# A change to a kernel

A Trainium2 kernel in Tile for eight cores. Each change is traced through the code before it is run; then its result is given, and at the end why.

## The inputs

From the reference program:

~~~python
kernel_name = 'mk_prb_d1_jaxref_r4_2a484f'
_drawn_inputs = setup_float32
def setup_float32(seed: int=0):
    np.random.seed(seed)
    _w = jnp.asarray
    def _L0_attn_setup():
        import jax, jax.numpy as jnp
        import numpy as np
        N_HEADS = 16
        D_MODEL = 256
        SEQ_LEN = 512
        BATCH = 4
        key = jax.random.key(0)
        k1, k2, k3 = jax.random.split(key, 3)
        std = 1.0 / np.sqrt(D_MODEL)
        x = jax.random.normal(k1, (BATCH, SEQ_LEN, D_MODEL), dtype=jnp.float32)
        w_qkv = std * jax.random.normal(k2, (D_MODEL, 3 * D_MODEL), dtype=jnp.float32)
        w_o = std * jax.random.normal(k3, (D_MODEL, D_MODEL), dtype=jnp.float32)
        return {'x': x, 'w_qkv': w_qkv, 'w_o': w_o}
    _L0_attn_in = _L0_attn_setup()
    def _L0_ffn_setup():
        import jax, jax.numpy as jnp
        import numpy as np
        B, T, C, E, K, CAP, H = (8, 512, 256, 8, 2, 1024, 1024)
        key = jax.random.key(0)
        ks = jax.random.split(key, 6)
        s = 0.02
        return {'x': jax.random.normal(ks[0], (B, T, C), jnp.float32), 'rw1': s * jax.random.normal(ks[1], (C, H), jnp.float32), 'rb1': jnp.zeros((H,), jnp.float32), 'rw2': s * jax.random.normal(ks[2], (H, E), jnp.float32), 'rb2': jnp.zeros((E,), jnp.float32), 'ew1': s * jax.random.normal(ks[3], (E, C, H), jnp.float32), 'eb1': jnp.zeros((E, H), jnp.float32), 'ew2': s * jax.random.normal(ks[4], (E, H, C), jnp.float32), 'eb2': jnp.zeros((E, C), jnp.float32)}
    _L0_ffn_in = _L0_ffn_setup()
    _d = {'L0_attn_x': _L0_attn_in['x'], 'L0_attn_w_qkv': _L0_attn_in['w_qkv'], 'L0_attn_w_o': _L0_attn_in['w_o'], 'L0_ffn_rw1': _L0_ffn_in['rw1'], 'L0_ffn_rb1': _L0_ffn_in['rb1'], 'L0_ffn_rw2': _L0_ffn_in['rw2'], 'L0_ffn_rb2': _L0_ffn_in['rb2'], 'L0_ffn_ew1': _L0_ffn_in['ew1'], 'L0_ffn_eb1': _L0_ffn_in['eb1'], 'L0_ffn_ew2': _L0_ffn_in['ew2'], 'L0_ffn_eb2': _L0_ffn_in['eb2']}
    _x0 = _d['L0_attn_x']
    _d['L0_attn_x'] = jax.random.normal(jax.random.fold_in(jax.random.key(0), 1), (8, 1024, 256), dtype=_x0.dtype)
    del _x0
    return _d
def setup_float32(seed=0):
    import zlib
    import numpy as np
    out = dict(_drawn_inputs(seed))
    spreads = {'L0_ffn_rb1': (0.0, 0.1),
     'L0_ffn_rb2': (0.0, 0.1),
     'L0_ffn_eb1': (0.0, 0.423),
     'L0_ffn_eb2': (0.0, 0.1)}
    factors = {}
    for name, (base, spread) in spreads.items():
        noise = np.random.default_rng([zlib.crc32(name.encode()), seed]).standard_normal(out[name].shape)
        drawn = base * np.exp(spread * noise) if base else spread * noise
        out[name] = jnp.asarray(drawn.astype(out[name].dtype))
    for name, factor in factors.items():
        out[name] = (out[name] * factor).astype(out[name].dtype)
    return out
def setup_inputs():
    return {k: jnp.asarray(v).astype(jnp.bfloat16) for k, v in setup_float32(0).items()}
~~~

## The kernel

This version passes the check below.

~~~python
import contextlib
import concourse.bass as bass
import concourse.tile as tile
from concourse import mybir
from concourse.masks import make_identity
from concourse.libnrt import PhysicalAddress
from concourse.replica_groups import get_dma_mask_from_physical, logical_to_physical_core_id
F32 = mybir.dt.float32
BF = mybir.dt.bfloat16
I32 = mybir.dt.int32
U32 = mybir.dt.uint32
ALU = mybir.AluOpType
ACTF = mybir.ActivationFunctionType
AX = mybir.AxisListType
GROUPS = [list(range(8))]
def input_shard_spec():
    ax = ("core_a", "core_b", "hbm")
    return {
        "L0_attn_x": (ax, None, None),
        "L0_ffn_ew1": (ax, None, None),
        "L0_ffn_eb1": (ax, None),
        "L0_ffn_ew2": (ax, None, None),
        "L0_ffn_eb2": (ax, None),
    }
def kernel(tc, ins, outs):
    nc = tc.nc
    out = outs[0]
    x = ins["L0_attn_x"]
    wqkv = ins["L0_attn_w_qkv"]
    wo = ins["L0_attn_w_o"]
    rw1, rb1, rw2, rb2 = (ins["L0_ffn_" + k] for k in ("rw1", "rb1", "rw2", "rb2"))
    ew1, eb1, ew2, eb2 = (ins["L0_ffn_" + k] for k in ("ew1", "eb1", "ew2", "eb2"))
    with contextlib.ExitStack() as st:
        cp = st.enter_context(tc.tile_pool(name="cp", bufs=1))
        wk = st.enter_context(tc.tile_pool(name="wk", bufs=2))
        ptp = st.enter_context(tc.tile_pool(name="ptp", bufs=6))
        dp = st.enter_context(tc.tile_pool(name="dp", bufs=1, space=bass.MemoryType.DRAM))
        ps_r = st.enter_context(tc.psum_pool(name="ps_r", bufs=7))
        ps_o = st.enter_context(tc.psum_pool(name="ps_o", bufs=1))
        st.enter_context(tc.manual_schedule(engines={mybir.EngineType.PE}))
        def bank(shape, dtype=F32):
            return ps_r.tile(shape, dtype, name="bk", tag="r")
        def heat(t, n):
            for _ in range(n):
                nc.tensor.matmul(t[:], lhsT=ones[:], rhs=ones512[:], start=True, stop=True)
        nc.scalar.preload_act_table_set("natural_log_exp_and_others")
        x8 = cp.tile([128, 8, 256], BF, name="x8")
        xsrc = x[:, :, :].rearrange("o (t p) c -> p (o t) c", p=128)
        nc.sync.dma_start(out=x8[:, 0:4, :], in_=xsrc[:, 0:4, :])
        nc.scalar.dma_start(out=x8[:, 4:8, :], in_=xsrc[:, 4:8, :])
        wqkv_s = cp.tile([128, 2, 768], BF, name="wqkv_s")
        nc.sync.dma_start(out=wqkv_s[:], in_=wqkv[:, :].rearrange("(c p) n -> p c n", p=128))
        rw1_s = cp.tile([128, 2, 1024], BF, name="rw1_s")
        nc.sync.dma_start(out=rw1_s[:], in_=rw1[:, :].rearrange("(c p) n -> p c n", p=128))
        rb1_b = cp.tile([128, 8], BF, name="rb1_b")
        nc.sync.dma_start(out=rb1_b[:], in_=rb1[:].rearrange("(p k) -> p k", k=8))
        rw2_s = cp.tile([128, 8, 8], BF, name="rw2_s")
        nc.sync.dma_start(out=rw2_s[:], in_=rw2[:, :].rearrange("(p k) e -> p k e", k=8))
        rb2_b = cp.tile([128, 8], BF, name="rb2_b")
        nc.sync.dma_start(out=rb2_b[:], in_=rb2[:].rearrange("(o e) -> o e", o=1).to_broadcast([128, 8]))
        eb1_b = cp.tile([128, 8], BF, name="eb1_b")
        nc.sync.dma_start(out=eb1_b[:], in_=eb1[:, :].rearrange("o (p k) -> p (o k)", k=8))
        eb2_b = cp.tile([128, 256], BF, name="eb2_b")
        nc.sync.dma_start(out=eb2_b[:], in_=eb2[:, :].to_broadcast([128, 256]))
        ew1_s = cp.tile([128, 2, 1024], BF, name="ew1_s")
        nc.sync.dma_start(out=ew1_s[:], in_=ew1[:, :, :].rearrange("o (c p) n -> p (o c) n", p=128))
        ew2_s = cp.tile([128, 8, 256], BF, name="ew2_s")
        nc.sync.dma_start(out=ew2_s[:], in_=ew2[:, :, :].rearrange("o (p k) c -> p (o k) c", k=8))
        wo_s = cp.tile([128, 2, 256], BF, name="wo_s")
        nc.sync.dma_start(out=wo_s[:], in_=wo[:, :].rearrange("(c p) n -> p c n", p=128))
        pid = nc.partition_id()
        eps = cp.tile([128, 1], F32, name="eps")
        nc.vector.memset(eps[:], 1e-5)
        ident = cp.tile([128, 128], BF, name="ident")
        make_identity(nc, ident[:])
        V = cp.tile([128, 8, 16, 17], BF, name="V")
        nc.vector.memset(V[:, :, :, 16:17], 1.0)
        ones512 = cp.tile([128, 512], BF, name="ones512")
        nc.vector.memset(ones512[:], 1.0)
        ones = ones512[:, 0:128]
        mk65 = cp.tile([128, 65], BF, name="mk65")
        nc.vector.memset(mk65[:], 0.0)
        rmask = cp.tile([128, 8, 64], F32, name="rmask")
        nc.vector.memset(rmask[:], 1.0)
        nc.vector.memset(rmask[:, :, 0:1], 0.0)
        own = cp.tile([128, 1], F32, name="own")
        nc.vector.tensor_copy(out=own[:], in_=rmask[:, bass.ds(pid, 1), 0])
        eb1_f = cp.tile([128, 8], F32, name="eb1_f")
        tri_le = cp.tile([128, 128], BF, name="tri_le")
        nc.gpsimd.affine_select(out=tri_le[:], in_=ones[:], pattern=[[1, 128]], base=0, channel_multiplier=-1,
                                compare_op=ALU.is_ge, fill=0.0)
        tri_gt = cp.tile([128, 128], BF, name="tri_gt")
        nc.gpsimd.affine_select(out=tri_gt[:], in_=ones[:], pattern=[[-1, 128]], base=-1, channel_multiplier=1,
                                compare_op=ALU.is_ge, fill=0.0)
        umat = cp.tile([128, 128], BF, name="umat")
        nc.gpsimd.memset(umat[:], -1.0)
        nc.gpsimd.affine_select(out=umat[:], in_=umat[:], pattern=[[-1, 128]], base=0, channel_multiplier=1,
                                compare_op=ALU.is_ge, fill=0.0)
        emap = cp.tile([128, 8, 8], F32, name="emap")
        nc.gpsimd.iota(emap[:], pattern=[[0, 8], [-1, 8]], base=8, channel_multiplier=0, allow_small_or_imprecise_dtypes=True)
        eoff = cp.tile([128, 8, 8], F32, name="eoff")
        nc.gpsimd.iota(eoff[:], pattern=[[1024, 8], [0, 8]], base=0, channel_multiplier=0, allow_small_or_imprecise_dtypes=True)
        iota_s = cp.tile([64, 1024], F32, name="iota_s")
        nc.gpsimd.iota(iota_s[:], pattern=[[1, 1024]], base=0, channel_multiplier=0, allow_small_or_imprecise_dtypes=True)
        scol = cp.tile([128, 8], F32, name="scol")
        nc.gpsimd.iota(scol[:], pattern=[[128, 8]], base=0, channel_multiplier=1, allow_small_or_imprecise_dtypes=True)
        gi = cp.tile([64, 1], I32, name="gi")
        nc.gpsimd.iota(gi[:], pattern=[[0, 1]], base=0, channel_multiplier=1)
        gm = cp.tile([64, 1], I32, name="gm")
        nc.vector.tensor_single_scalar(out=gm[:], in_=gi[:], scalar=7, op=ALU.bitwise_and)
        rt = cp.tile([64, 2], BF, name="rt")
        nc.vector.tensor_scalar(out=rt[:, 0:1], in0=gm[:], scalar1=0.0, scalar2=None, op0=ALU.is_equal)
        nc.vector.tensor_scalar(out=rt[:, 1:2], in0=rt[:, 0:1], scalar1=-8.0, scalar2=1.0, op0=ALU.mult, op1=ALU.add)
        nc.vector.memset(rt[0:1, :], 0.0)
        w4 = wqkv_s[:].rearrange("p c (h k) -> p c h k", k=48)
        wq_s = cp.tile([128, 2, 16, 32], BF, name="wq_s")
        nc.gpsimd.tensor_copy(out=wq_s[:], in_=w4[:, :, :, 0:32])
        wk_s = cp.tile([128, 2, 16, 32], BF, name="wk_s")
        wk_copy = nc.gpsimd.tensor_copy(out=wk_s[:], in_=w4[:, :, :, 16:48])
        def evac(on_act, o, i):
            if on_act:
                nc.scalar.copy(out=o, in_=i)
            else:
                nc.vector.tensor_copy(out=o, in_=i)
        xn = cp.tile([128, 8, 256], BF, name="xn")
        xnT = cp.tile([128, 2, 1024], BF, name="xnT")
        mvs, rss = {}, {}
        def ln_stats(h):
            stats = wk.tile([128, 4, 6], F32, name="stats")
            mvs[h] = wk.tile([128, 4, 2], F32, name="mv")
            for t in range(4):
                nc.vector.bn_stats(out=stats[:, t, :], in_=x8[:, 4 * h + t, :])
            for t in range(4):
                nc.vector.bn_aggr(out=mvs[h][:, t, :], in_=stats[:, t, :])
        def ln_rstd(h):
            rss[h] = wk.tile([128, 4], F32, name="rs")
            nc.scalar.activation(out=rss[h][:], in_=mvs[h][:, :, 1], func=ACTF.Ln, bias=eps[:])
            nc.scalar.activation(out=rss[h][:], in_=rss[h][:], func=ACTF.Exp, scale=-0.5)
        def ln_apply(h):
            for t in range(4):
                nc.vector.tensor_scalar(out=xn[:, 4 * h + t, :], in0=x8[:, 4 * h + t, :], scalar1=mvs[h][:, t, 0:1],
                                        scalar2=rss[h][:, t:t + 1], op0=ALU.subtract, op1=ALU.mult)
        def xn_transpose(h):
            pts = [bank([128, 512], BF) for _ in range(2)]
            for c in range(2):
                for t in range(4):
                    nc.tensor.transpose(pts[c][:, t * 128:(t + 1) * 128], xn[:, 4 * h + t, c * 128:(c + 1) * 128], ident[:])
            return pts
        def xn_evac(h, pts):
            for c in range(2):
                evac(c == 0, xnT[:, c, 512 * h:512 * h + 512], pts[c][:])
        warm = bank([128, 512])
        heat(warm, 12)
        with tc.manual_schedule(engines={mybir.EngineType.DVE, mybir.EngineType.Activation}):
            ln_stats(0)
            ln_rstd(0)
            ln_apply(0)
            pts0 = xn_transpose(0)
            ln_stats(1)
            xn_evac(0, pts0)
            ln_rstd(1)
            ln_apply(1)
        xn_all = dp.tile([8192, 256], BF, name="xn_all")
        with tc.collective(replica_groups=GROUPS, shared_outs=[xn_all[:]], sems=1, stream="x") as cc:
            (recv,) = cc.sems
            inc = cc.remote_dma_broadcast_einops(xn_all[:].rearrange("(r p c) f -> p r (c f)", r=8, p=128),
                                                 xn[:].rearrange("p c f -> p (c f)"), remote_sem=recv,
                                                 repeat="R p f -> S p R f")
            cc.wait_inc(recv, inc, acquire=[xn_all[:]])
        QK = [cp.tile([128, 1024], BF, name=f"QK{g}") for g in range(4)]
        KV = [cp.tile([128, 1024], BF, name=f"KV{g}") for g in range(4)]
        def proj(g, hh, which, on_act=False):
            dst, w = ((QK, wq_s), (KV, wk_s))[which]
            pp = bank([128, 512])
            for c in range(2):
                nc.tensor.matmul(pp[:], lhsT=w[:, c, 4 * g:4 * g + 4, :].rearrange("p h k -> p (h k)"),
                                 rhs=xnT[:, c, 512 * hh:512 * hh + 512], start=c == 0, stop=c == 1)
            evac(on_act, dst[g][:, 512 * hh:512 * hh + 512], pp[:])
            if hh:
                for a in range(4):
                    nc.sync.dma_start(out=KV[g][32 * a:32 * a + 16, 512:1024], in_=QK[g][32 * a + 16:32 * a + 32, 512:1024])
        def vproj(t2, on_act=False):
            pv_ = bank([128, 2, 256])
            for i in range(2):
                t = 2 * t2 + i
                for c in range(2):
                    nc.tensor.matmul(pv_[:, i, :], lhsT=xnT[:, c, t * 128:(t + 1) * 128],
                                     rhs=w4[:, c, :, 32:48], start=c == 0, stop=c == 1)
            evac(on_act, V[:, 2 * t2:2 * t2 + 2, :, 0:16], pv_[:].rearrange("p t (h d) -> p t h d", d=16))
        big = cp.tile([128, 16384], BF, name="big")
        rhT = big[:, 0:8192].rearrange("p (k n) -> p k n", k=8)
        hT = big[:, 8192:16384].rearrange("p (k n) -> p k n", k=8)
        allfin = big[:].rearrange("p (t r c) -> p t r c", t=4, r=8)
        def ffn1(w, b, src, dst, hh, k, on_act=False):
            w_v = w[:].rearrange("p c (m k) -> p c k m", k=8)
            pp = bank([128, 512])
            for c in range(2):
                nc.tensor.matmul(pp[:], lhsT=w_v[:, c, k, :], rhs=src[:, c, 512 * hh:512 * hh + 512],
                                 start=c == 0, stop=c == 1)
            if on_act:
                return nc.scalar.activation(out=dst[:, k, 512 * hh:512 * hh + 512], in_=pp[:], func=ACTF.Relu, bias=eb1_f[:, k:k + 1])
            return nc.vector.tensor_scalar(out=dst[:, k, 512 * hh:512 * hh + 512], in0=pp[:], scalar1=b[:, k:k + 1],
                                           scalar2=0.0, op0=ALU.add, op1=ALU.max)
        L = cp.tile([128, 8, 8], F32, name="L")
        def logits(t):
            pl = bank([128, 512])
            heat(pl, 1 if t > 3 else 0)
            pl = pl[:, 0:8]
            for k in range(8):
                nc.tensor.matmul(pl, lhsT=rhT[:, k, t * 128:(t + 1) * 128], rhs=rw2_s[:, k, :], start=k == 0, stop=k == 7)
            nc.vector.tensor_tensor(out=L[:, t, :], in0=pl, in1=rb2_b[:], op=ALU.add)
        oh = cp.tile([128, 2, 8, 8], F32, name="oh")
        mine = cp.tile([128, 8, 8], BF, name="mine")
        every = cp.tile([128, 8, 64], BF, name="every")
        ev = every[:].rearrange("p r (e t) -> p e r t", e=8)
        pg = cp.tile([128, 2, 8], F32, name="pg")
        def route():
            def pick(src, i):
                m = cp.tile([128, 8], F32, name=f"m{i}")
                nc.vector.tensor_reduce(out=m[:], in_=src[:], axis=AX.X, op=ALU.max)
                k = cp.tile([128, 8, 8], F32, name=f"k{i}")
                nc.vector.tensor_tensor(out=k[:], in0=src[:], in1=m[:].unsqueeze(2).to_broadcast([128, 8, 8]), op=ALU.is_equal)
                nc.vector.tensor_tensor(out=k[:], in0=k[:], in1=emap[:], op=ALU.mult)
                km = cp.tile([128, 8], F32, name=f"km{i}")
                nc.vector.tensor_reduce(out=km[:], in_=k[:], axis=AX.X, op=ALU.max)
                nc.vector.tensor_tensor(out=oh[:, i], in0=k[:], in1=km[:].unsqueeze(2).to_broadcast([128, 8, 8]), op=ALU.is_equal)
                return m
            m1 = pick(L, 0)
            L2 = cp.tile([128, 8, 8], F32, name="L2")
            nc.vector.scalar_tensor_tensor(out=L2[:], in0=oh[:, 0], scalar=-1e30, in1=L[:], op0=ALU.mult, op1=ALU.add)
            m2 = pick(L2, 1)
            T["routed"] = nc.vector.tensor_tensor(out=mine[:].rearrange("p e t -> p t e"), in0=oh[:, 0], in1=oh[:, 1], op=ALU.add)
            with tc.collective(replica_groups=GROUPS, shared_outs=[every[:]], sems=1) as cc:
                (recv,) = cc.sems
                inc = cc.remote_dma_broadcast_einops(every[:], mine[:].rearrange("p e t -> p (e t)"), remote_sem=recv,
                                                     repeat="R p f -> S p R f")
                cc.wait_inc(recv, inc, acquire=[every[:]])
            ew = cp.tile([128, 8], F32, name="ew")
            nc.vector.tensor_tensor(out=ew[:], in0=m2[:], in1=m1[:], op=ALU.subtract)
            nc.scalar.activation(out=ew[:], in_=ew[:], func=ACTF.Exp)
            nc.vector.tensor_scalar(out=pg[:, 0, :], in0=ew[:], scalar1=1.0, scalar2=None, op0=ALU.add)
            nc.vector.reciprocal(out=pg[:, 0, :], in_=pg[:, 0, :])
            nc.vector.tensor_tensor(out=pg[:, 1, :], in0=pg[:, 0, :], in1=ew[:], op=ALU.mult)
        def expert_slots():
            nc.vector.tensor_copy(out=mk65[:, 1:65].rearrange("p (r t) -> p r t", t=8),
                                  in_=ev[:, bass.ds(pid, 1), :, :].rearrange("p o r t -> p (o r) t"))
            ex = cp.tile([128, 64], BF, name="ex")
            nc.vector.tensor_tensor_scan(out=ex[:], data0=ones[:, 0:64], data1=mk65[:, 0:64], initial=0.0,
                                         op0=ALU.mult, op1=ALU.add)
            pc = bank([128, 512])
            heat(pc, 2)
            pc = pc[0:64, 0:130]
            nc.tensor.matmul(pc[:, 0:128], lhsT=mk65[:, 1:65], rhs=tri_le[:], start=True, stop=False)
            nc.tensor.matmul(pc[:, 0:128], lhsT=mk65[:, 0:64], rhs=tri_gt[:], start=False, stop=True)
            nc.tensor.matmul(pc[:, 128:129], lhsT=ex[:], rhs=ones[:, 0:1], start=True, stop=True)
            tp = cp.tile([64, 1], F32, name="tp")
            nc.vector.tensor_copy(out=tp[:], in_=pc[:, 128:129])
            dC = cp.tile([64, 128], BF, name="dC")
            nc.vector.tensor_copy(out=dC[:], in_=pc[:, 0:128])
            S = cp.tile([64, 1024], BF, name="S")
            for h in range(2):
                step_s = nc.vector.tensor_scalar(out=S[:, 512 * h:512 * h + 512], in0=iota_s[:, 512 * h:512 * h + 512], scalar1=tp[:],
                                        scalar2=None, op0=ALU.is_ge)
            with tc.issue_after(step_s.ins):
                guard_max(0)
            yield 3
            pr = bank([128, 8, 2])
            for hi in range(8):
                nc.tensor.matmul(pr[:, hi, :], lhsT=S[:, hi * 128:hi * 128 + 128], rhs=rt[:], start=True, stop=True)
            cnt = cp.tile([128, 8], F32, name="cnt")
            rowb = cp.tile([128, 8], F32, name="rowb")
            nc.vector.tensor_copy(out=rowb[:], in_=pr[:, :, 1])
            nc.vector.scalar_tensor_tensor(out=rowb[:], in0=pr[:, :, 0], scalar=1024.0, in1=rowb[:], op0=ALU.mult, op1=ALU.add)
            idx = [cp.tile([128, 4], U32, name=f"idx{h}") for h in range(2)]
            for h in range(2):
                pgc = bank([128, 4, 128])
                for i in range(4):
                    hi = 4 * h + i
                    nc.tensor.matmul(pgc[:, i, :], lhsT=S[:, hi * 128:hi * 128 + 128], rhs=dC[:], start=True, stop=True)
                for i in range(4):
                    hi = 4 * h + i
                    junk = wk.tile([128, 128], BF, name="junk")
                    nc.vector.tensor_scalar(out=junk[:], in0=pgc[:, i, :], scalar1=scol[:, hi:hi + 1], scalar2=0.0,
                                            op0=ALU.is_le, op1=ALU.add, accum_out=cnt[:, hi:hi + 1])
                hs = slice(4 * h, 4 * h + 4)
                idf = wk.tile([128, 4], F32, name="idf")
                nc.vector.scalar_tensor_tensor(out=idf[:], in0=cnt[:, hs], scalar=8.0, in1=rowb[:, hs], op0=ALU.mult, op1=ALU.add)
                T["idx_ins"] = nc.vector.tensor_scalar(out=idx[h][:], in0=idf[:], scalar1=8191.0, scalar2=None, op0=ALU.min)
                for i in range(4):
                    nc.gpsimd.indirect_dma_start(out=xg[:, 4 * h + i, :], out_offset=None, in_=xn_all[:],
                                                 in_offset=bass.IndirectOffsetOnAxis(ap=idx[h][:, i:i + 1], axis=0))
                yield 1.5
        def owner_slots():
            pa = bank([128, 512])
            nc.tensor.matmul(pa[:], lhsT=ones[:], rhs=ev, start=True, stop=True)
            pb = bank([128, 8, 8])
            nc.tensor.matmul(pb[:].rearrange("p e t -> p (e t)"), lhsT=umat[:], rhs=mine[:].rearrange("p e t -> p (e t)"),
                             start=True, stop=True)
            incl = cp.tile([128, 8, 64], F32, name="incl")
            nc.vector.tensor_tensor_scan(out=incl[:].rearrange("p e t -> p (e t)"), data0=rmask[:].rearrange("p e t -> p (e t)"),
                                         data1=pa[:], initial=0.0, op0=ALU.mult, op1=ALU.add)
            posO = cp.tile([128, 8, 8], F32, name="posO")
            nc.vector.tensor_tensor(out=posO[:], in0=incl[:, :, bass.ds(pid * 8, 8)], in1=pb[:], op=ALU.add)
            keep = cp.tile([128, 8, 8], F32, name="keep")
            nc.vector.tensor_scalar(out=keep[:], in0=posO[:], scalar1=1024.0, scalar2=None, op0=ALU.is_lt)
            pq = cp.tile([128, 8, 8], F32, name="pq")
            nc.vector.tensor_scalar(out=pq[:], in0=posO[:], scalar1=1023.0, scalar2=None, op0=ALU.min)
            nc.vector.tensor_tensor(out=pq[:], in0=pq[:], in1=eoff[:], op=ALU.add)
            tmp = cp.tile([128, 2, 8, 8], F32, name="tmp")
            nc.vector.tensor_tensor(out=tmp[:], in0=oh[:], in1=pq[:].rearrange("p e t -> p t e").unsqueeze(1).to_broadcast([128, 2, 8, 8]), op=ALU.mult)
            s = cp.tile([128, 2, 8], F32, name="s")
            nc.vector.tensor_reduce(out=s[:], in_=tmp[:], axis=AX.X, op=ALU.add)
            tmp2 = cp.tile([128, 2, 8, 8], F32, name="tmp2")
            nc.vector.tensor_tensor(out=tmp2[:], in0=oh[:], in1=keep[:].rearrange("p e t -> p t e").unsqueeze(1).to_broadcast([128, 2, 8, 8]), op=ALU.mult)
            w = cp.tile([128, 2, 8], F32, name="w")
            nc.vector.tensor_reduce(out=w[:], in_=tmp2[:], axis=AX.X, op=ALU.add)
            nc.vector.tensor_tensor(out=w[:], in0=w[:], in1=pg[:], op=ALU.mult)
            si = cp.tile([128, 2, 8], I32, name="si")
            nc.vector.tensor_copy(out=si[:], in_=s[:])
            parts = []
            for i, (sh1, op1, msk, op2) in enumerate((
                    (0x300, ALU.bitwise_and, 3, ALU.logical_shift_left),
                    (0x1C00, ALU.bitwise_and, 2, ALU.arith_shift_right),
                    (0x7F, ALU.bitwise_and, 1, ALU.logical_shift_left),
                    (7, ALU.arith_shift_right, 1, ALU.bitwise_and))):
                q = cp.tile([128, 2, 8], I32, name=f"q{i}")
                nc.vector.tensor_scalar(out=q[:], in0=si[:], scalar1=sh1, scalar2=msk, op0=op1, op1=op2)
                parts.append(q)
            rows = cp.tile([128, 2, 8], I32, name="rows")
            nc.vector.tensor_tensor(out=parts[0][:], in0=parts[0][:], in1=parts[1][:], op=ALU.bitwise_or)
            nc.vector.tensor_tensor(out=parts[2][:], in0=parts[2][:], in1=parts[3][:], op=ALU.bitwise_or)
            T["rows_ins"] = nc.vector.tensor_tensor(out=rows[:], in0=parts[0][:], in1=parts[2][:], op=ALU.bitwise_or)
            T["rows"], T["w"] = rows, w
        def weight_diag(t):
            for k in range(2):
                gs.tensor_scalar(out=dg[:, k, t, :], in0=ident[:], scalar1=T["w"][:, k, t:t + 1], scalar2=1.0, op0=ALU.mult, op1=ALU.mult)
        eo = cp.tile([128, 8, 256], BF, name="eo")
        eo_all = dp.tile([8192, 256], BF, name="eo_all")
        eo_v = eo_all[:].rearrange("(q r p c) f -> q p r (c f)", q=4, r=8, p=128)
        xg = cp.tile([128, 8, 256], BF, name="xg")
        xgT = cp.tile([128, 2, 1024], BF, name="xgT")
        gk = cp.tile([128, 8, 2, 256], BF, name="gk")
        dg = cp.tile([128, 2, 8, 128], BF, name="dg")
        fin = cp.tile([128, 8, 256], BF, name="fin")
        atq = cp.tile([128, 8, 256], BF, name="atq")
        ov = out[:, :, :].rearrange("b (t p) c -> p t b c", p=128)
        T = {}
        def xg_transpose(hh):
            for c in range(2):
                pt = bank([128, 512], BF)
                for t in range(4):
                    nc.tensor.transpose(pt[:, t * 128:(t + 1) * 128], xg[:, 4 * hh + t, c * 128:(c + 1) * 128], ident[:])
                nc.vector.tensor_copy(out=xgT[:, c, 512 * hh:512 * hh + 512], in_=pt[:])
        def ffn2(c2, cc):
            pe2 = bank([128, 2, 256])
            for i in range(2):
                c = 2 * c2 + i
                if i:
                    yield 1.5
                for k in range(8):
                    nc.tensor.matmul(pe2[:, i, :], lhsT=hT[:, k, c * 128:(c + 1) * 128], rhs=ew2_s[:, k, :],
                                     start=k == 0, stop=k == 7)
            nc.vector.tensor_tensor(out=eo[:, 2 * c2:2 * c2 + 2, :], in0=pe2[:],
                                    in1=eb2_b[:].unsqueeze(1).to_broadcast([128, 2, 256]), op=ALU.add)
            T["eo_inc"] = cc.remote_dma_broadcast_einops(eo_v[c2], eo[:, 2 * c2:2 * c2 + 2, :].rearrange("p c f -> p (c f)"),
                                                         remote_sem=cc.sems[c2], repeat="R p f -> S p R f")
            yield 1.5
        PIECES = [(0, 2), (2, 2), (4, 2), (6, 1), (7, 1)]
        def combine_moe(n):
            t0, nt = PIECES[n]
            pw = bank([128, nt, 256])
            for i in range(nt):
                for k in range(2):
                    nc.tensor.matmul(pw[:, i, :], lhsT=dg[:, k, t0 + i, :], rhs=gk[:, t0 + i, k, :],
                                     start=i == 0 and k == 0, stop=False)
            return pw
        def combine(n, cc, pw=None):
            t0, nt = PIECES[n]
            if t0 < 7:
                merge(t0, t0 + nt, 0, 256)
            atT = wk.tile([128, 2, nt * 128], BF, name="atT")
            pt = bank([128, 2, nt * 128], BF)
            for i in range(nt):
                for c in range(2):
                    nc.tensor.transpose(pt[:, c, i * 128:(i + 1) * 128], atq[:, t0 + i, c * 128:(c + 1) * 128], ident[:])
            nc.vector.tensor_copy(out=atT[:], in_=pt[:])
            pw = pw or combine_moe(n)
            for i in range(nt):
                for c in range(2):
                    nc.tensor.matmul(pw[:, i, :], lhsT=atT[:, c, i * 128:i * 128 + 128], rhs=wo_s[:, c, :],
                                     start=False, stop=i == nt - 1 and c == 1)
            nc.vector.tensor_tensor(out=fin[:, t0:t0 + nt, :], in0=pw[:], in1=x8[:, t0:t0 + nt, :], op=ALU.add)
            slot = allfin[:, t0 // 2, :, 256 * (t0 % 2):256 * (t0 % 2) + 256 * nt]
            for arm in tc.SwitchCoreId([mybir.EngineType.Pool]):
                rank = arm.logical % 8
                base = arm.logical - rank
                phys = [logical_to_physical_core_id(base + r, arm.node_id_4) for r in range(8)]
                masks = [get_dma_mask_from_physical(phys[r], phys[0]) for r in range(8)]
                if rank == 0:
                    if n == 0:
                        cc.wait_entry_barrier(synchronizes=[big[:]])
                    cc.wait_inc(cc.sems[n], sum(bin(m_).count("1") for m_ in masks[1:]), acquire=[slot])
                else:
                    pa = PhysicalAddress.from_phys(phys[0], node_id=arm.node_id_4)
                    cc.remote_dma(slot[:, rank], fin[:, t0:t0 + nt, :].rearrange("p t c -> p (t c)"),
                                  remote_sem=cc.sems[n], pid=pa.pnc, routing_id=pa.rid, dma_engine_mask=masks[rank])
            for t in range(t0, t0 + nt):
                nc.sync.dma_start(out=ov[:, t, 0], in_=fin[:, t, :])
                nc.sync.dma_start(out=ov[:, t, 1:8], in_=slot[:, 1:8, (t - t0) * 256:(t - t0) * 256 + 256])
        with tc.issue_after(wk_copy.ins):
            nc.gpsimd.tensor_copy(out=eb1_f[:], in_=eb1_b[:])
        slow = cp.tile([128, 8, 256], BF, name="slow")
        nc.gpsimd.memset(slow[:], 0.0)
        unsafe = cp.tile([128, 1], I32, name="unsafe")
        gs = nc.gpsimd
        def tree(buf, op):
            n = buf.shape[-1]
            while n > 1:
                n //= 2
                lo, hi = buf[..., 0:n], buf[..., n:2 * n]
                if op == ALU.max:
                    gs.tensor_tensor(out=hi, in0=hi, in1=lo, op=ALU.subtract)
                    gs.tensor_scalar(out=hi, in0=hi, scalar1=0.0, scalar2=None, op0=ALU.max)
                    gs.tensor_tensor(out=lo, in0=lo, in1=hi, op=ALU.add)
                else:
                    gs.tensor_tensor(out=lo, in0=lo, in1=hi, op=op)
        am = cp.tile([128, 4], F32, name="am")
        def guard_max(g):
            nc.vector.tensor_reduce(out=am[:, g:g + 1], in_=QK[g][:], axis=AX.X, op=ALU.max, apply_absolute_value=True)
        def guard():
            row = cp.tile([1, 4, 2, 16, 4], F32, name="row")
            nc.sync.dma_start(out=row[:].rearrange("o a w d g -> o (a w d) g"), in_=am[:])
            cst = cp.tile([128, 2], F32, name="cst")
            for i, v in enumerate((-1.0, 2.718281828459045)):
                gs.memset(cst[:, i:i + 1], v)
            pr_ = cp.tile([1, 4, 4, 16], F32, name="pr_")
            for a in range(4):
                gs.tensor_tensor(out=pr_[:, a].rearrange("o g d -> o d g"), in0=row[:, a, 0], in1=row[:, a, 1], op=ALU.mult)
            tree(pr_[:], ALU.add)
            hm = cp.tile([1, 16], F32, name="hm")
            gs.tensor_scalar(out=hm[:], in0=pr_[:, :, :, 0].rearrange("o a g -> o (a g)"), scalar1=1280.0, scalar2=None, op0=ALU.is_le)
            tree(hm[:], ALU.mult)
            flag = cp.tile([1, 1], I32, name="flag")
            gs.tensor_scalar(out=flag[:], in0=hm[:, 0:1], scalar1=-1.0, scalar2=1.0, op0=ALU.mult, op1=ALU.add)
            flag_d = dp.tile([1, 1], I32, name="flag_d")
            nc.sync.dma_start(out=flag_d[:], in_=flag[:])
            nc.sync.dma_start(out=unsafe[:], in_=flag_d[:].to_broadcast([128, 1]))
            qk_d = dp.tile([4, 128, 1024], BF, name="qk_d")
            v_d = dp.tile([16, 1024, 16], BF, name="v_d")
            s_ = cp.tile([128, 1024], F32, name="s_")
            mt = cp.tile([128, 1024], F32, name="mt")
            s0 = cp.tile([128, 1], F32, name="s0")
            kb = cp.tile([128, 2048], BF, name="kb")
            qt = cp.tile([128, 16], BF, name="qt")
            pd = cp.tile([128, 2048], F32, name="pd")
            pe = cp.tile([128, 16, 128], F32, name="pe")
            pkd = pd[:].rearrange("p (k d) -> p k d", d=16)
            pdk = pd[:].rearrange("p (d k) -> p d k", d=16)
            with tc.If(gs.value_load(flag[0:1, 0:1], min_val=0, max_val=1)):
                for g in range(4):
                    gs.dma_start(out=qk_d[g], in_=QK[g][:])
                for h in range(16):
                    gs.dma_start(out=v_d[h].rearrange("(t p) d -> p t d", p=128), in_=V[:, :, h, 0:16])
                for t in range(8):
                    n = 128 * t + 128
                    for h in range(16):
                        g, a = divmod(h, 4)
                        with nc.allow_non_contiguous_dma("head dimension of 128 tokens"):
                            gs.dma_start(out=qt[:], in_=qk_d[g, 32 * a:32 * a + 16, t * 128:t * 128 + 128].rearrange("d p -> p d"))
                        for j in range(t + 1):
                            gs.dma_start(out=kb[:].rearrange("p (d k) -> p d k", d=16),
                                         in_=qk_d[g, 32 * a + 16:32 * a + 32, j * 128:j * 128 + 128].unsqueeze(0).to_broadcast([128, 16, 128]))
                            gs.tensor_tensor(out=pkd, in0=kb[:].rearrange("p (d k) -> p k d", d=16),
                                             in1=qt[:].unsqueeze(1).to_broadcast([128, 128, 16]), op=ALU.mult)
                            tree(pkd, ALU.add)
                            gs.tensor_copy(out=s_[:, j * 128:j * 128 + 128], in_=pkd[:, :, 0])
                        gs.tensor_copy(out=s0[:], in_=s_[:, 0:1])
                        gs.tensor_scalar(out=s_[:, 0:n], in0=s_[:, 0:n], scalar1=s0[:], scalar2=None, op0=ALU.subtract)
                        if n < 1024:
                            gs.memset(s_[:, n:], 0.0)
                        last = s_[:, n - 128:n]
                        gs.affine_select(out=last, in_=last, pattern=[[-1, 128]], base=0, channel_multiplier=1,
                                         compare_op=ALU.is_ge, fill=0.0)
                        gs.tensor_copy(out=mt[:], in_=s_[:])
                        tree(mt[:], ALU.max)
                        gs.tensor_scalar(out=s_[:], in0=s_[:], scalar1=mt[:, 0:1], scalar2=None, op0=ALU.subtract)
                        gs.tensor_scalar(out=s_[:], in0=s_[:], scalar1=1.0 / 16.0, scalar2=None, op0=ALU.mult)
                        gs.tensor_tensor(out=s_[:], in0=cst[:, 1:2].to_broadcast([128, 1024]), in1=s_[:], op=ALU.pow)
                        if n < 1024:
                            gs.memset(s_[:, n:], 0.0)
                        gs.affine_select(out=last, in_=last, pattern=[[-1, 128]], base=0, channel_multiplier=1,
                                         compare_op=ALU.is_ge, fill=0.0)
                        gs.tensor_copy(out=mt[:], in_=s_[:])
                        tree(mt[:], ALU.add)
                        gs.tensor_tensor(out=mt[:, 0:1], in0=mt[:, 0:1], in1=cst[:, 0:1], op=ALU.pow)
                        for j in range(t + 1):
                            gs.dma_start(out=kb[:], in_=v_d[h:h + 1, j * 128:j * 128 + 128, :].rearrange("o k d -> o (k d)").to_broadcast([128, 2048]))
                            o_ = pdk if j else pe[:]
                            gs.tensor_tensor(out=o_, in0=kb[:].rearrange("p (k d) -> p d k", d=16),
                                             in1=s_[:, j * 128:j * 128 + 128].unsqueeze(1).to_broadcast([128, 16, 128]), op=ALU.mult)
                            if j:
                                gs.tensor_tensor(out=pe[:], in0=pe[:], in1=o_, op=ALU.add)
                        tree(pe[:], ALU.add)
                        gs.tensor_scalar(out=slow[:, t, 16 * h:16 * h + 16], in0=pe[:, :, 0], scalar1=mt[:, 0:1], scalar2=None, op0=ALU.mult)
        def merge(t0, t1, c0, c1):
            o_ = atq[:, t0:t1, c0:c1]
            nc.vector.copy_predicated(out=o_, mask=unsafe[:].unsqueeze(2).to_broadcast([128, t1 - t0, c1 - c0]), data=slow[:, t0:t1, c0:c1])
        def moe():
            for hh in range(2):
                for k in range(8):
                    ffn1(rw1_s, rb1_b, xnT, rhT, hh, k)
                    yield 1
                    if hh == 0 and k in (1, 5):
                        for wh in range(2):
                            proj(1 + (k == 5), 0, wh)
                            yield 1
                    if hh == 1 and k == 1:
                        for wh in range(2):
                            proj(3, 0, wh)
                            yield 1
                    if hh == 1 and k % 2:
                        logits(k // 2)
                        yield 0.3
            T["heat"] = 2
            for t in range(4, 8):
                logits(t)
                yield 1.5
            route()
            def late(g):
                with tc.issue_after(T["routed"].ins):
                    proj(g, 1, 0)
                    if g in (1, 2):
                        vproj(1 + g)
            late(0)
            yield 3
            late(1)
            yield 3
            slots = expert_slots()
            yield next(slots)
            late(2)
            yield next(slots)
            yield next(slots)
            late(3)
            with tc.issue_after(T["idx_ins"].ins):
                for g in (1, 2):
                    guard_max(g)
            yield 12
            T["heat"] = 0
            cc = tc.collective(replica_groups=GROUPS, shared_outs=[eo_all[:]], sems=4)
            with cc as cc:
                xg_transpose(0)
                yield 1
                for k in range(8):
                    ev_ = ffn1(ew1_s, eb1_b, xgT, hT, 0, k, k % 3 == 1 and k < 7)
                    yield 1
                    if k == 4:
                        with tc.issue_after(ev_.ins):
                            guard_max(3)
                guard()
                xg_transpose(1)
                yield 1
                for k in range(8):
                    ev_ = ffn1(ew1_s, eb1_b, xgT, hT, 1, k, k in (2, 5))
                    yield 1
                    if k in (1, 4):
                        yield from ffn2(k // 3, cc)
                        if k == 1:
                            with tc.issue_after(ev_.ins):
                                owner_slots()
                            for t in range(8):
                                weight_diag(t)
                for c2 in (2, 3):
                    yield from ffn2(c2, cc)
                for c2 in range(4):
                    cc.wait_inc(cc.sems[c2], T["eo_inc"], acquire=[eo_v[c2]])
            rows = T["rows"]
            with tc.collective(replica_groups=GROUPS, shared_outs=[big[:]], sems=5) as cc:
                yield 6
                for t in range(8):
                    for k in range(2):
                        nc.gpsimd.indirect_dma_start(out=gk[:, t, k, :], out_offset=None, in_=eo_all[:],
                                                     in_offset=bass.IndirectOffsetOnAxis(ap=rows[:, k, t:t + 1].bitcast(U32), axis=0))
                    yield 3
                    if t == 4:
                        combine(0, cc)
                    if t == 6:
                        combine(1, cc)
                yield 3
                while ("done", 5, 3) not in T:
                    yield 3
                combine(2, cc)
                yield 3
                while ("done", 6, 3) not in T:
                    yield 3
                combine(3, cc)
                pw = combine_moe(4)
                while "all_steps" not in T:
                    yield 3
                T["att_done"]()
                combine(4, cc, pw)
        steps = []
        for c, g in [(c, g) for g in range(4) for c in range(2)] + [(2, g) for g in range(4)]:
            for n in range(c + 1):
                keys = [(2 * c, 0), (2 * c + 1, 128)] if n == 0 else [(2 * n - 2, 0), (2 * n - 1, 0)]
                steps.append((g, 2 * c, 2, keys, 2 if n == 0 else 0, n == 0, n == c))
        for t in (6, 7):
            for g in range(4):
                steps.append((g, t, 1, [(j, 0) for j in (t, 0, 1, 2)], 1, True, False))
                steps.append((g, t, 1, [(j, 0) for j in range(3, t)], 0, False, True))
        def scores(step):
            g, t0, nt, keys, diag, _, _ = step
            q0, qw = 128 * t0, 128 * nt
            pT = ptp.tile([128, 4, 512], BF, name="pT", tag="pT")
            bks = [bank([128, 512]) for _ in range(4)]
            heat(bks[0], T.get("heat", 0))
            wd = 0
            for j, o in keys:
                for a in range(4):
                    nc.tensor.matmul(bks[a][:, wd:wd + qw - o], lhsT=KV[g][32 * a:32 * a + 16, j * 128:j * 128 + 128],
                                     rhs=QK[g][32 * a:32 * a + 16, q0 + o:q0 + qw], start=True, stop=True)
                wd += qw - o
            for a in range(4):
                nc.scalar.activation(out=pT[:, a, 0:wd], in_=bks[a][:, 0:wd], func=ACTF.Exp, scale=1.0 / 16.0)
            for i in range(diag):
                v = pT[:, :, 256 * i:256 * i + 128]
                if t0 < 6 and (t0, g) not in ((4, 1), (4, 2)):
                    nc.gpsimd.affine_select(out=v, in_=v, pattern=[[0, 4], [1, 128]], base=0, channel_multiplier=-1,
                                            compare_op=ALU.is_ge, fill=0.0)
                else:
                    nc.vector.tensor_tensor(out=v, in0=v, in1=tri_le[:].unsqueeze(1).to_broadcast([128, 4, 128]), op=ALU.mult)
            return (pT,)
        def values(step, pT):
            g, t0, nt, keys, _, first, last = step
            if first:
                T["po"] = ps_o.tile([128, 2, 4, 17], F32, name="po", tag="o")
            po = T["po"]
            todo, o = [], 0
            for j, skip in keys:
                for t in range(skip // 128, nt):
                    todo += [(j, t, a, o) for a in range(4)]
                    o += 128
            for n, (j, t, a, o) in enumerate(todo):
                nc.tensor.matmul(po[:, t, a, :], lhsT=pT[:, a, o:o + 128], rhs=V[:, j, 4 * g + a, :],
                                 start=first and n == 0, stop=last and n == len(todo) - 1)
            if last:
                rc = wk.tile([128, 2, 4, 1], F32, name="rc")
                nc.vector.reciprocal(out=rc[:, 0:nt], in_=po[:, 0:nt, :, 16:17])
                nc.vector.tensor_tensor(out=atq[:, t0:t0 + nt, 64 * g:64 * g + 64].rearrange("p t (a d) -> p t a d", d=16),
                                        in0=po[:, 0:nt, :, 0:16], in1=rc[:, 0:nt].to_broadcast([128, nt, 4, 16]), op=ALU.mult)
                if t0 == 7:
                    merge(t0, t0 + 1, 64 * g, 64 * g + 64)
                T["done", t0 + nt - 1, g] = True
        pending = []
        def att_done():
            while pending:
                values(*pending.pop(0))
        T["att_done"] = att_done
        for wh in range(2):
            proj(0, 0, wh, True)
        vproj(0, True)
        pending.append((steps[0], *scores(steps[0])))
        xn_evac(1, xn_transpose(1))
        vproj(1, True)
        m = moe()
        credit = 3.0
        for step in steps[1:]:
            pending.append((step, *scores(step)))
            if len(pending) > 2:
                values(*pending.pop(0))
            credit += 3.0
            while credit > 0:
                credit -= next(m)
        T["all_steps"] = True
        for _ in m:
            pass
~~~

## The check

Each version is built for the chip and then run in the instruction-level simulator with its race detector on. The run must end, and the outputs must be finite and agree with the reference within bounds. A version can fail by a data race, a semaphore race, a deadlock, NaN or inf, wrong values, a read of memory that it has not written, or a refusal by the build. The simulator fills memory that was never written with NaN and refuses most reads of bytes that still belong to an earlier tile. Tile gives a tile its slot at its first write; tiles of one tag take their slots in the order in which the code first writes them, while other ready work may be reordered; a deadlock over slots is found when the kernel is built.

## Change 1, to the kernel above

~~~diff
--- before.py
+++ after.py
@@ -35,11 +35,16 @@
         wk = st.enter_context(tc.tile_pool(name="wk", bufs=2))
         ptp = st.enter_context(tc.tile_pool(name="ptp", bufs=6))
         dp = st.enter_context(tc.tile_pool(name="dp", bufs=1, space=bass.MemoryType.DRAM))
-        ps_r = st.enter_context(tc.psum_pool(name="ps_r", bufs=7))
         ps_o = st.enter_context(tc.psum_pool(name="ps_o", bufs=1))
+        banks = st.enter_context(contextlib.ExitStack())
+        PS = {"one": banks.enter_context(tc.psum_pool(name="ps_r", bufs=7))}
         st.enter_context(tc.manual_schedule(engines={mybir.EngineType.PE}))
         def bank(shape, dtype=F32):
-            return ps_r.tile(shape, dtype, name="bk", tag="r")
+            return PS["one"].tile(shape, dtype, name="bk", tag="r")
+        def pair_banks():
+            banks.close()
+            PS["two"] = banks.enter_context(tc.psum_pool(name="ps_d", bufs=3))
+            PS["one"] = banks.enter_context(tc.psum_pool(name="ps_s", bufs=1))
         def heat(t, n):
             for _ in range(n):
                 nc.tensor.matmul(t[:], lhsT=ones[:], rhs=ones512[:], start=True, stop=True)
@@ -248,7 +253,7 @@
             nc.vector.tensor_tensor_scan(out=ex[:], data0=ones[:, 0:64], data1=mk65[:, 0:64], initial=0.0,
                                          op0=ALU.mult, op1=ALU.add)
             pc = bank([128, 512])
-            heat(pc, 2)
+            heat(pc, 4)
             pc = pc[0:64, 0:130]
             nc.tensor.matmul(pc[:, 0:128], lhsT=mk65[:, 1:65], rhs=tri_le[:], start=True, stop=False)
             nc.tensor.matmul(pc[:, 0:128], lhsT=mk65[:, 0:64], rhs=tri_gt[:], start=False, stop=True)
@@ -379,11 +384,11 @@
             if t0 < 7:
                 merge(t0, t0 + nt, 0, 256)
             atT = wk.tile([128, 2, nt * 128], BF, name="atT")
-            pt = bank([128, 2, nt * 128], BF)
+            pt = PS["two"].tile([128, 2, 512], F32, name="bk2", tag="d")[:, 0, 0:nt * 128].bitcast(BF).rearrange("p (c n) -> p c n", c=2)
             for i in range(nt):
                 for c in range(2):
                     nc.tensor.transpose(pt[:, c, i * 128:(i + 1) * 128], atq[:, t0 + i, c * 128:(c + 1) * 128], ident[:])
-            nc.vector.tensor_copy(out=atT[:], in_=pt[:])
+            nc.vector.tensor_copy(out=atT[:], in_=pt)
             pw = pw or combine_moe(n)
             for i in range(nt):
                 for c in range(2):
@@ -521,7 +526,7 @@
                     if hh == 1 and k % 2:
                         logits(k // 2)
                         yield 0.3
-            T["heat"] = 2
+            T["heat"] = 3
             for t in range(4, 8):
                 logits(t)
                 yield 1.5
@@ -574,6 +579,7 @@
                 for c2 in range(4):
                     cc.wait_inc(cc.sems[c2], T["eo_inc"], acquire=[eo_v[c2]])
             rows = T["rows"]
+            pair_banks()
             with tc.collective(replica_groups=GROUPS, shared_outs=[big[:]], sems=5) as cc:
                 yield 6
                 for t in range(8):
@@ -611,16 +617,25 @@
             g, t0, nt, keys, diag, _, _ = step
             q0, qw = 128 * t0, 128 * nt
             pT = ptp.tile([128, 4, 512], BF, name="pT", tag="pT")
-            bks = [bank([128, 512]) for _ in range(4)]
-            heat(bks[0], T.get("heat", 0))
+            if "two" in PS:
+                two = [PS["two"].tile([128, 2, 512], F32, name="bk2", tag="d") for _ in range(2)]
+                bks = [two[a // 2][:, a % 2, :] for a in range(4)]
+            else:
+                two = None
+                bks = [bank([128, 512]) for _ in range(4)]
+                heat(bks[0], T.get("heat", 0))
             wd = 0
             for j, o in keys:
                 for a in range(4):
                     nc.tensor.matmul(bks[a][:, wd:wd + qw - o], lhsT=KV[g][32 * a:32 * a + 16, j * 128:j * 128 + 128],
                                      rhs=QK[g][32 * a:32 * a + 16, q0 + o:q0 + qw], start=True, stop=True)
                 wd += qw - o
-            for a in range(4):
-                nc.scalar.activation(out=pT[:, a, 0:wd], in_=bks[a][:, 0:wd], func=ACTF.Exp, scale=1.0 / 16.0)
+            if two:
+                for a in range(2):
+                    nc.scalar.activation(out=pT[:, 2 * a:2 * a + 2, 0:wd], in_=two[a][:, :, 0:wd], func=ACTF.Exp, scale=1.0 / 16.0)
+            else:
+                for a in range(4):
+                    nc.scalar.activation(out=pT[:, a, 0:wd], in_=bks[a][:, 0:wd], func=ACTF.Exp, scale=1.0 / 16.0)
             for i in range(diag):
                 v = pT[:, :, 256 * i:256 * i + 128]
                 if t0 < 6 and (t0, g) not in ((4, 1), (4, 2)):
~~~

### Trace

1. Hunks in order.
 - Pools: `ps_o` opens first. `ps_r` (7 banks) moves into an inner ExitStack `banks`. `bank()` reads `PS["one"]`. `pair_banks()` closes `banks` and opens `ps_d` (3 bufs) and `ps_s` (1 buf).
 - `heat(pc, 2)` becomes 4 in `expert_slots`.
 - `combine`: `pt` becomes a BF view of part of a two-bank tile, tag "d", and the copy takes `pt`.
 - `T["heat"]` goes from 2 to 3.
 - `pair_banks()` is called after the eo waits, before the last collective.
 - `scores`: once "two" exists, two [128,2,512] tiles replace four banks, and two Exp instructions replace four.

2. PSUM space. `po` is 2*4*17*4 = 544 bytes, padded to one bank. Before the switch, 1 + 7 = 8 banks. After it, a "d" tile is 2*512*4 = 4096 bytes = 2 banks, so 3 bufs take 6, `ps_s` takes 1 and `ps_o` takes 1, total 8. This fits exactly, provided `ps_r` is gone. `banks.close()` precedes both new pools. `ps_o` was opened before `ps_r`, so `ps_r` is the innermost of all pools when it is closed, and `ps_o` keeps its bank.

3. Is an old `ps_r` tile still used after the close? `pair_banks()` runs inside `moe()`, resumed by `next(m)`. In the driver loop `scores(step)` has returned by then, with its Exps written in the code; `pending` carries only `pT`, and `values` touches `po` and `pT`. In `moe`, the `xg_transpose`, `ffn1`, `ffn2`, `expert_slots` and `owner_slots` banks are each consumed before `cc.wait_inc` on the eo semaphores. The late `proj` and `vproj` evacuate within themselves. The only bank carried across yields afterwards is `pw = combine_moe(4)`, from the new `ps_s`. Every old tile's last access precedes the close in the code.

4. Can handing the memory over deadlock? A new "d" write on PE needs the old readers finished. Those are Exps and evacuations on ACT and evacuations on DVE. Could an old Exp wait for a PE instruction issued later? An Exp of step s writes a `pT` slot, with six bufs. The previous user is step s-6, whose `values` was issued once `len(pending) > 2`, so at most three steps lag. That `values` precedes the Exp's matmuls on the manually ordered PE. `po` has one slot, but its reciprocal and multiply depend on earlier PE work only. No cycle forms.

5. Slots inside `ps_d`. The first scores after the switch take slots 0 and 1, the next take 2 and 0, the next 1 and 2. First writes run a = 0,1,2,3, so `two[0]` is first written before `two[1]`, matching code order. A third tile may wait for an Exp, and that Exp needs only matmuls already issued: the whole key loop for a step needs just its own two tiles. `combine`'s `pt` takes one slot, freed by the DVE copy to `atT`. `atT` has two bufs in `wk`, freed by the wo matmuls of an earlier combine. That closes.

6. One slot in `ps_s`: who else wants it? After the switch `bank()` is called by `combine_moe` alone, since `logits`, `ffn1`, `ffn2`, `proj` and `vproj` are finished and the scores use "two". combine(0): `pw` is filled, then read by the add into `fin`, which frees it. combine(3) does the same, then `combine_moe(4)` waits for that add; the add needs wo matmuls already ahead on PE. During the hold, later steps issue `scores` from "d" and `values` from "o". combine(4) takes `pt` from "d" and finishes `pw`. No second holder exists, so the single slot only serialises.

7. Indices in `scores`. `bks[a] = two[a // 2][:, a % 2, :]`: a=0 gives tile 0 bank 0; a=1 tile 0 bank 1; a=2 tile 1 bank 0; a=3 tile 1 bank 1. Do two row tiles share a bank? K slices start at partitions 0, 32, 64 and 96, hence four row tiles, and the Trainium skill's PSUM page says different row tiles must not write one bank at once. Each a has its own 2 KiB bank (512 fp32), so none share.

8. The Exp reads `two[a][:, :, 0:wd]`, shape [128,2,wd], into `pT[:, 2a:2a+2, 0:wd]`. For n == 0, widths are 256 + 128 = 384; middle steps 256 + 256 = 512; t=6 second part, keys 3..5, 384; t=7 second part, 512. Both halves are written 0:wd by the same loop, so no unwritten column is read at 384. Heads 0,1 land in `pT` 0,1 and heads 2,3 in 2,3, as `values` expects. One ScalarE access over two banks is supported: the Trainium skill's advanced-details page says trn2 reads multiple PSUM banks with one instruction. Free size 1024 is below the 4K limit.

9. `pt` in `combine`. `[:, 0, 0:nt*128]` is nt*128 fp32, nt*512 bytes. As BF that is nt*256 elements, split c=2 to [128,2,nt*128]. nt=2 gives 1024 bytes, nt=1 gives 512 bytes; both sit in the first bank. Transposes write runs of 128 BF at offsets 0, 128, 256, 384 elements, even and word aligned, so the skill's two-slots-per-word rule places each element. The input `atq` is BF, matching the output view. `atT` has the same shape, and the copy reads exactly what was written. The size-changing bitcast of a contiguous innermost dimension is well formed.

10. Accumulation bits. `pw` opens with `start=i == 0 and k == 0`, clearing its whole bank; i=1 then finds clear bits on other columns and overwrites. Nothing else uses that bank meanwhile. Scores use start=True for each product and never add, so a later clear loses no data.

11. Heat and control flow. Four `heat` matmuls on `pc` write before the real start=True matmuls into it, on PE in order; three on `bks[0]` likewise. `T["heat"]` is 0 before the switch, so the branch without heat drops nothing. `PS["two"]` in `combine` is always after `pair_banks()`. The loops on `("done", 5, 3)` and `("done", 6, 3)` still end: the driver's last two pending steps are both of t=7, and yields are unchanged.

12. Weighing. The riskiest new access is the first `ps_d` matmul onto bytes of the closed `ps_r`; step 3 shows every old tile consumed before `banks.close()`, and step 4 shows no backward wait. What remains uncertain is the builder's treatment of closing a pool mid-kernel and of the bitcast, neither shown to fail. The forecast is a pass.

Verdict before the run: it passes the check (chance of passing: 82 in 100).

### Result

The version passed the check.

## Why change 1 passed

A near version deadlocked:

~~~text
concourse.bass_interp.DeadlockException: Deadlock detected!
Tile bk_18075 (needed by I-18076, InstMatmult from kernel.py::390) is waiting for a slot of tag 'r' of pool 'ps_s' (bufs=1); all of that tag's slots are held by bk_18034.
If the tiles on a line above must be live at the same time, raise bufs= for their tag or give some of them another tag.
Core 0, ins I-18077, InstMatmult from kernel.py::390 deadlocked waiting for instruction I-18076, InstMatmult from kernel.py::390 to start in instruction I-18077
Core 0, ins I-18078, InstTensorCopy from kernel.py::391 deadlocked waiting for instruction I-18077, InstMatmult from kernel.py::390 to complete in instruction I-18078
[cut]
~~~

From that version to this one:

~~~diff
--- before.py
+++ after.py
@@ -385,9 +385,9 @@
                 merge(t0, t0 + nt, 0, 256)
             atT = wk.tile([128, 2, nt * 128], BF, name="atT")
-            pt = bank([128, 2, nt * 128], BF)
+            pt = PS["two"].tile([128, 2, 512], F32, name="bk2", tag="d")[:, 0, 0:nt * 128].bitcast(BF).rearrange("p (c n) -> p c n", c=2)
             for i in range(nt):
                 for c in range(2):
                     nc.tensor.transpose(pt[:, c, i * 128:(i + 1) * 128], atq[:, t0 + i, c * 128:(c + 1) * 128], ident[:])
-            nc.vector.tensor_copy(out=atT[:], in_=pt[:])
+            nc.vector.tensor_copy(out=atT[:], in_=pt)
             pw = pw or combine_moe(n)
             for i in range(nt):
~~~

The easiest place to break was the single slot of `ps_s`. `pw = combine_moe(4)` takes it through `bank([128, nt, 256])` in the driver loop's last pass, with the `values` of two pending steps still to be issued, and `combine(4, cc, pw)` then needs a transpose buffer. `pw` is freed only after the `fin` add, which needs the `wo_s` matmuls. Those need `atT`, copied from `pt`. PE runs in manual order.

So if `pt` came from `bank`, its first transpose would wait for the slot that `pw` holds, and `pw` would wait for that transpose. In the near version `pt = bank([128, 2, nt * 128], BF)` did this. The message names tag 'r' of `ps_s` (bufs=1), one holder (bk_18034, `pw`, the only other kind of tile with that tag after the switch) and one waiter (bk_18075, `pt`, needed by the transpose at line 390). I-18076 and I-18077 fit the two transposes of a one-tile piece, and I-18078 the copy into `atT`. Earlier pieces pass no `pw`, so there `pt` is copied out before `pw` asks for the slot.

In this version `pt` comes from tag "d" in `PS["two"]`. Its slots are freed by Exps or by a copy, none of which waits for `pw`. The deciding rule, a slot is reused only after its holder's last access, comes from the code and the message.

On a chip. No chip run of this version is shown, and a pass in the simulator leaves that open.

The trace in hindsight. Step 6 decided it: it listed the callers of `bank()` after the switch, saw `pw` held until combine(4), and noted that combine(4) takes `pt` from "d". Its sentence "later steps issue `scores` from "d"" is false: counting the yields against the credit, `combine_moe(4)` runs in the loop's last pass, after the last `scores`, so during the hold only the `values` of the two pending steps are issued. The conclusion about the slot does not change.

Step 5, "that Exp needs only matmuls already issued", does not name the `pT` slot that the Exp also needs, one of six: it is freed by the `values` of six steps before, which stand ahead of the Exp's score matmuls on PE.

Step 4, "depend on earlier PE work only", omits the `rc` tile, which has two slots in `wk`, freed by an earlier DVE multiply. Neither adds a cycle.

The result settles both doubts left in step 12: the builder accepts closing `ps_r` mid-kernel, and it accepts the bitcast view.

To carry over. When a change cuts a PSUM tag to one slot, list every tile of that tag requested while another is still held, especially one passed in as an argument such as `pw`, and check that the holder's release does not depend on the new request.
